# A change to a kernel

A Trainium2 kernel in raw Bass for eight cores. Each change is traced through the code before it is run; then its result is given, and at the end why.

## The inputs

The reference program's inputs, by name, type and shape, before any split over the cores:

~~~text
L0_attn_x: float32 [8, 2048, 1024]
L0_attn_Wq: float32 [1024, 1024]
L0_attn_Wk: float32 [1024, 1024]
L0_attn_Wv: float32 [1024, 1024]
L0_attn_Wo: float32 [1024, 1024]
L0_attn_Wd: float32 [1, 1024]
L0_attn_bd: float32 [1]
L0_attn_out_scale: float32 [1]
L0_ffn_kernel: float32 [1024, 1024]
L0_ffn_bias: float32 [1024]
L0_ffn_a: float32 [1024, 16]
L0_ffn_b: float32 [16, 1024]
L1_attn_W_write: float32 [1024, 1024]
L1_attn_W_read: float32 [1024, 1024]
L1_attn_decay: float32 []
L1_attn_log_alpha: float32 []
L1_ffn_W1: float32 [4096, 1024]
L1_ffn_b1: float32 [4096]
L1_ffn_W2: float32 [1024, 4096]
L1_ffn_b2: float32 [1024]
~~~

## The kernel

This version passes the check below. Parts that the changes do not touch are left out, as marked.

~~~python
import numpy as np
import ml_dtypes
import concourse.bass as bass
import concourse.mybir as mybir
from concourse.bass_utils import run_bass_kernel_spmd
F32 = mybir.dt.float32
BF16 = mybir.dt.bfloat16
FP8 = mybir.dt.float8e4
AF = mybir.ActivationFunctionType
ALU = mybir.AluOpType
AX = mybir.AxisListType
D = 1024
T = 2048
NC8 = 8
NT = 4
TS = 512
NCH = 16
DFF = 4096
NF = 32
CH = 2064
PAD = 16
NEG = -1.0e30
MAGIC = 12582912.0
QUN = 2.0 ** -9
EPS_LN = 1.0e-5
EPS_BN = 1.0e-5
EPS_LD = 1.0e-8
S_RX, S_CT, S_B1, S_IN = 0, 16, 80, 112
S_N = 128
class Waits:
    def __init__(self, eng):
        self.eng, self.had = eng, {}
    def wait_ge(self, sem, value):
        if value > self.had.get(sem.name, 0):
            self.had[sem.name] = value
            self.eng.wait_ge(sem, value)
SCORE0 = [(j, i) for j in range(NT) for i in range(4 * j, NCH)]
SCORE1 = [(j, i) for j in range(NT) for i in range(4 * j + 4)]
KA = 5
# ... lines 40 to 43 left out
MASK_TRI = {n: 1 + sum(i - 4 * j < 4 for j, i in SCORE0[:n]) for n, (j, i) in enumerate(SCORE0) if i - 4 * j < 4}
PASSES = [(0, 0, 7), (0, 1, 8), (1, 1, 7), (1, 0, 7)]
def ffn1_steps():
    out = []
    for n in range(7):
        out += [("p1", n)] + ([("r12", n - 1), ("p7", n - 1)] if n else []) + [("side", 2 * n), ("p5", n), ("p2", n)]
        out += ([("p4", n - 1)] if n else []) + [("side", 2 * n + 1), ("p6", n), ("p3", n)]
    out += [("p1", 7), ("r12", 6), ("p7", 6), ("side", 14), ("p5", 7), ("p6", 7), ("p4", 6), ("side", 15)]
    return out + [("p2", 7), ("p7", 7), ("side", 16), ("p3", 7), ("r12", 7), ("side", 17), ("p4", 7)]
# ... lines 53 to 57 left out
GP_ORDER = (4, 5, 6, 7, 0, 1, 2, 3)
GP_AT = {ec: n + 1 for n, ec in enumerate(GP_ORDER)}
KERN_AT = {("p7", 5): (0, 1), ("p2", 6): (2,), ("p3", 6): (3,), ("p7", 6): (4, 5), ("p3", 7): (6, 7)}
# ... lines 61 to 100 left out
HS_ORDER = [(0, s) for s in ("S1", "S2", "S3", "S4")] + [(u + 1, F2_NEXT[k]) for u, k in F2_STEPS if k in F2_NEXT and u < 3]
HS_AT = {g: n + 1 for n, g in enumerate(HS_ORDER)}
HS_READ = {"S1": "Y5", "S2": "X6", "S3": "X7", "S4": "Y3"}
UNIT_SLOT = [0, 1, 2, 3] * 4 + [0, 1, 2, 3, 6, 7] * 2 + [0, 1, 2, 3] + [4, 5, 3, 8] * 8
UNIT_FILL = [UNIT_SLOT[:u + 1].count(UNIT_SLOT[u]) for u in range(64)]
UNIT_PRIOR = [max((v for v in range(u) if UNIT_SLOT[v] == UNIT_SLOT[u]), default=None) for u in range(64)]
W1_RULE = {"S1": ("A21", "+", "A22"), "S2": ("S1", "-", "A11"), "S4": ("A12", "-", "S2"), "S3": ("A11", "-", "A21")}
W2_RULE = {"T1": ("B12", "-", "B11"), "T2": ("B22", "-", "T1"), "T4": ("B21", "-", "T2"), "T3": ("B22", "-", "B12")}
SUMS = {("w1", 0): [(s, k) for k in range(4) for s in ("S1", "S2", "S4", "S3")],
# ... lines 110 to 112 left out
SUM_UNIT = {("w1", 0): 0, ("w2", 0): 16, ("w1", 1): 32, ("w2", 1): 48}
def build_nc():
    nc = bass.Bass("TRN2", target_bir_lowering=False)
    ctx = []
    def din(name, shape, dt=F32):
        return nc.dram_tensor(name, shape, dt, kind="ExternalInput").ap()
# ... lines 119 to 122 left out
    WoT = din("WoT", [D, D])
# ... lines 124 to 137 left out
    out = nc.dram_tensor("out", [T, D], F32, kind="ExternalOutput").ap()
    res_d = nc.dram_tensor("res_d", [T, D], F32, kind="Internal").ap()
    w1_d = nc.dram_tensor("w1_d", [128, 28672], FP8, kind="Internal").ap()
    w2_d = nc.dram_tensor("w2_d", [128, 28672], FP8, kind="Internal").ap()
    bnc = nc.dram_tensor("bnc", [1, 16], F32, kind="Internal").ap()
    def held_until_end(cm):
        h = cm.__enter__()
        ctx.append(cm)
        return h
    def sb(name, shape, dt):
        return held_until_end(nc.sbuf_tensor(name, shape, dt))
    def sem(name):
        return held_until_end(nc.semaphore(name))
    def sems(name, n):
        return [sem(f"{name}{k}") for k in range(n)]
    XN = sb("XN", [128, NC8 * CH], BF16)
    V = sb("V", [128, NCH * 1024], BF16)
    R = [sb(f"R{k}", [128, 8192], BF16) for k in range(6)]
    P = sb("P", [128, NCH * 512], BF16)
    XR = sb("XR", [128, 4096], F32)
    ident = sb("identS", [128, 128], BF16)
    MC = sb("MC", [128, 1024], F32)
    MS, CV = MC[:, 0:512], MC[:, 512:1024]
# ... lines 161 to 165 left out
    pb = [held_until_end(nc.psum_tensor(f"pb{k}", [128, 512], F32)) for k in range(8)]
# ... lines 167 to 169 left out
    PF = P.ap().bitcast(F32)
    ncol = [0]
    def cols(n=1):
        a = ncol[0]
        ncol[0] += n
        assert ncol[0] <= 208
        return col[:, a:a + n]
    c_eps, c_eld, c_mh = cols(), cols(), cols()
    st = [cols(12) for _ in range(2)]
    mv = [cols(2) for _ in range(3)]
    lnv = [cols() for _ in range(3)]
    rs = [cols() for _ in range(3)]
    r1 = [cols() for _ in range(3)]
    nm = [cols() for _ in range(3)]
# ... lines 184 to 195 left out
    osc = small[:, S_IN + 1:S_IN + 2]
    ldb_c = [cols(16), logit, ldt]
    XN3 = XN.ap().rearrange("p (a c) -> p a c", a=NC8)
    def xn(dc, t0, n):
        a = dc * CH + PAD + t0
        return XN[:, a:a + n]
    def xkey(dc, i):
        a = dc * CH + PAD - 1 + 128 * i
        return XN[:, a:a + 128]
    def xn_cols(c):
        return XN3[:, :, PAD + 128 * c:PAD + 128 * c + 128]
    def rows(w, k, n=1):
        if n == 1:
            return bass.AP(w.tensor, k * 128 * D, [[D, 128], [1, D]])
        return bass.AP(w.tensor, k * 128 * D, [[D, 128], [128 * D, n], [1, D]])
    def half_rows(w, k, a, n):
        if n == 1:
            return bass.AP(w.tensor, k * 128 * D + a, [[D, 128], [1, 512]])
        return bass.AP(w.tensor, k * 128 * D + a, [[D, 128], [128 * D, n], [1, 512]])
    def spread(w):
        return bass.AP(w.tensor, 0, [[0, 128], [1, D]])
    def wsq(r, k, a, n):
        return r[:, k * 1024 + a:k * 1024 + a + n]
    xr = [XR[:, 1024 * k:1024 * k + 1024] for k in range(4)]
    xna = [xnat[:, 0:1024], xnat[:, 1024:2048]]
    wdr = PF[:, 0:1024]
    wdj = P[:, 6144:7168]
    Wvo, Wf, G = R[2], R[2], R[5]
    wvo_part = [Rf[5][:, 512 * dc:512 * dc + 512] for dc in range(8)]
    Wp = XR.ap().bitcast(BF16)
    kqf = [Rf[3][:, 0:2048], Rf[3][:, 2048:4096], Rf[4][:, 0:2048], Rf[4][:, 2048:4096]]
    aTs = [xnat[32 * q:32 * q + 16, 0:1024] for q in range(4)]
    bms = [xnat[32 * q:32 * q + 16, 1024:2048] for q in range(4)]
    ngm = A8.ap().bitcast(BF16)
    identF, wmc = PF[:, 1024:1152], PF[:, 1152:1280]
    mask = [Rf[0][:, 512 * k:512 * k + 512] for k in range(3)]
    Bc = Rf[0][:, 1536:2048]
    DT = Rf[0][:, 2048:2560]
    b0r = Rf[0][:, 2560:3584]
    NG = R[0][:, 7168:7680]
# ... lines 236 to 240 left out
    def halves(r):
        return r.rearrange("p (h k c) -> p h k c", h=2, k=4)
    def quad(r):
        return r.rearrange("p (k c) -> p k c", k=4)
# ... lines 245 to 248 left out
    def w7_blk(g, name):
        at = {"A11": (0, 0), "A21": (0, 512), "A12": (1, 0), "A22": (1, 512), "S3": (0, 512), "T3": (0, 512)}
        if name[0] in "AB" or name in at:
            src = R[3 * (1 - g)] if name[0] in "AS" else R[3 * (1 - g) + 1]
            h, c = at.get(name) or {"B11": (0, 0), "B12": (0, 512), "B21": (1, 0), "B22": (1, 512)}[name]
            return halves(src.ap())[:, h, :, c:c + 512]
        return quad(w7_sum[g, name])
# ... lines 256 to 258 left out
    def w7_kept(step, n):
        i = {"p1": 0, "p2": 0, "p6": 1, "p3": 1, "p5": 2, "p7": 2}[step]
        return w7_tmp[0 if n % 2 == 0 else 1 if n < 4 else 2][i]
    def w7_out(step, n):
        m, hf = {"p2": (0, 0), "p3": (0, 512), "p4": (4, 0), "p7": (4, 512)}[step]
        return wsq(G if n >= 4 else Wp, n % 4 + m, hf, 512)
    def vc(c, hf):
        return V[:, c * 1024 + hf * 512:c * 1024 + hf * 512 + 512]
    def pt(i, a, n):
        return P[:, i * 512 + a:i * 512 + a + n]
# ... lines 269 to 271 left out
    def unit_place(u):
        n, blk = u % 16, u // 32
        k, i = divmod(n, 4)
        if u // 16 % 2 == 0:
            h, dc = i // 2, k + 4 * (i % 2)
            src = bass.AP(W1T.tensor, 128 * dc * DFF + 2048 * blk + 1024 * h, [[DFF, 128], [1, 1024]])
            return src, R8[5][:, 8192 * h + 1024 * dc:8192 * h + 1024 * dc + 1024]
        f = 2 * k + i % 2 + 8 * (i // 2)
        return rows(W2T, 16 * blk + f), R8[0][:, 1024 * f:1024 * f + 1024]
    def w1_piece(name, k):
        at = {"A11": 0, "A12": 1, "A21": 2, "S3": 2, "A22": 3}
        if name in at:
            return w1k[:, at[name], k, :]
        a = 4096 * {"S1": 0, "S2": 1, "S4": 2}[name] + 1024 * k
        return R8[2][:, a:a + 1024]
    def w2_piece(name, k):
        at = {"B11": (0, 0), "B12": (0, 512), "T3": (0, 512), "B21": (1, 0), "B22": (1, 512)}
        if name in at:
            h, c = at[name]
            return w2k[:, h, k, :].rearrange("p (f c) -> p f c", f=2)[:, :, c:c + 512]
        a = 4096 * {"T1": 0, "T2": 1, "T4": 2}[name] + 1024 * k
        return R8[1][:, a:a + 1024].rearrange("p (f c) -> p f c", f=2)
    Xs = XR.ap().bitcast(BF16).rearrange("p (n k c) -> p n k c", n=4, k=4)
    def x_blk(p, kh, th):
        a = PAD + TS * (2 * p + th)
        return XN3[:, 4 * kh:4 * kh + 4, a:a + TS]
# ... lines 298 to 302 left out
    def h_blk(u, th, kh):
        a = 256 * u + 128 * th
        return Hv[:, 8 * kh:8 * kh + 8, a:a + 128]
    stash = [(w1_d, 0, R8[5]), (w1_d, 16384, R8[2]), (w2_d, 0, R8[0]), (w2_d, 16384, R8[1])]
    def stash_ap(i, k):
        d, a, o = stash[i]
        n = 4096 if a == 0 else 3072
        return bass.AP(d.tensor, a + n * k, [[28672, 128], [1, n]]), o[:, n * k:n * k + n]
    d_small, d_ident, d_wd, d_b2, d_tab1, d_lora = (sem(f"d_{k}") for k in ("small", "ident", "wd", "b2", "tab1", "lora"))
    d_wvo = sems("d_wvo", 8)
    d_wol = sems("d_wol", 2)
# ... lines 314 to 323 left out
    d_out = sems("d_out", 8)
    d_put = sems("d_put", 4)
    d_get = sems("d_get", 4)
    m_wvo, m_turn, m_v0, m_w7, m_max, m_lora, m_gp = (sem(f"m_{k}") for k in ("wvo", "turn", "v0", "w7", "max", "lora", "gp"))
    m_s0, m_o0, m_v1, m_s1, m_pv, m_f1, m_f2 = (sem(f"m_{k}") for k in ("s0", "o0", "v1", "s1", "pv", "f1", "f2"))
    a_part, a_wvo, a_ln, a_land, a_v0, a_dec, a_w7, a_gp = (
        sem(f"a_{k}") for k in ("part", "wvo", "ln", "land", "v0", "dec", "w7", "gp"))
    a_mask, a_tab, a_tr, a_stat, a_v1, a_unit, a_keep, a_relu = (
        sem(f"a_{k}") for k in ("mask", "tab", "tr", "stat", "v1", "unit", "keep", "relu"))
    v_cst, v_wvo, v_pad, v_st, v_ag, v_nm, v_lgt, v_dec, v_ws, v_w7, v_idf, v_kq0, v_kq, v_mask, v_tab, v_p0, v_wf = (
        sem(f"v_{k}") for k in ("cst", "wvo", "pad", "st", "ag", "nm", "lgt", "dec", "ws", "w7", "idf", "kq0", "kq", "mask", "tab",
                                "p0", "wf"))
    v_o0, v_ad, v_p1, v_pv, v_thr, v_unit, v_xs, v_b1, v_plus, v_hs, v_y = (
        sem(f"v_{k}") for k in ("o0", "ad", "p1", "pv", "thr", "unit", "xs", "b1", "plus", "hs", "y"))
    v_sum = {("w1", 0): sem("v_w1s0"), ("w2", 0): sem("p_w2s0"), ("w1", 1): sem("v_w1s1"), ("w2", 1): sem("v_w2s1")}
    p_b0, p_b2, p_thr = (sem(f"p_{k}") for k in ("b0", "b2", "thr"))
    def sum_done(w, blk, name, k):
        if (name, k) in SUMS[w, blk]:
            return v_sum[w, blk], SUMS[w, blk].index((name, k)) + 1
        return v_unit, SUM_UNIT[w, blk] + 4 * k + 4
    def w7_ready(g, name):
        if name[0] in "ST":
            return v_ws, 8 * g + W7_SUMS.index(name) + 1
        return (d_qk if g else d_wp)[int(name in ("A12", "A22", "B21", "B22"))], 32
    def w7_done(g, dc, hf):
        n = 4 * g + dc % 4
        step = {(0, 0): "p2", (0, 1): "p3", (1, 0): "p4", (1, 1): "p7"}[dc // 4, hf]
        return (a_w7, W7_ACT["p4", n]) if step == "p4" else (v_w7, W7_DVE[step, n])
    def w1_ready(e, name, k):
        if e == 3:
            return d_get[1 if name in ("S1", "S2", "S4") else 0], 64
        return sum_done("w1", PASSES[e][1], name, k)
    def w2_ready(e, name, k):
        if e == 3:
            return d_get[3 if name in ("T1", "T2", "T4") else 2], 64
        return sum_done("w2", PASSES[e][1], name, k)
    def turned(c):
        return d_turn[c % 2], 16 * (c // 2 + 1)
    def h_ready(e, f, th):
        return a_relu, RELU_AT[e, f, th]
    bank = {}
    def tensor(t):
        w = Waits(t)
        ring = [0]
        held = [None] * 8
        def take(name, sem, value):
            b = ring[0] % 8
            ring[0] += 1
            if held[b]:
                w.wait_ge(*held[b])
            held[b] = (sem, value)
            bank[name] = b
            return b
        def turn(c):
            b = take(("turn", c), a_land, c + 1)
            o = xna[c % 2]
            w.wait_ge(v_nm, c + 1)
            w.wait_ge(d_ident, 16)
            for dc in range(NC8):
                i = t.transpose(pbB[b][:, dc * 128:(dc + 1) * 128], o[:, dc * 128:(dc + 1) * 128], ident[:, :])
            i.then_inc(m_turn, 1)
        def wvo_product(b, dc, hf, k, first, last):
            i = t.matmul(pb[b][:, :], wsq(R[0], k, dc * 128, 128), wsq(R[1], k, hf * 512, 512),
                         start=(k == first), stop=(k == last))
            if k == last:
                i.then_inc(m_wvo, 1)
        bs = [take(("part", dc), a_part, dc + 1) for dc in range(8)]
        for k in range(KA):
            w.wait_ge(d_wvo[k], 32)
            for dc in range(8):
                wvo_product(bs[dc], dc, 1, k, 0, KA - 1)
        bs = []
        w.wait_ge(d_wol[0], 16)
        for dc in range(8):
            bs.append(take(("wvo", dc, 0), a_wvo, dc + 1))
            for k in range(2):
                wvo_product(bs[dc], dc, 0, k, 0, 7)
        w.wait_ge(d_wol[1], 16)
        for dc in range(8):
            for k in range(2, KA):
                wvo_product(bs[dc], dc, 0, k, 0, 7)
        for k in range(KA, 8):
            w.wait_ge(d_wvo[k], 32)
            for dc in range(8):
                wvo_product(bs[dc], dc, 0, k, 0, 7)
        for dc in range(8):
            b = take(("wvo", dc, 1), v_wvo, dc + 1)
            for k in range(KA, 8):
                wvo_product(b, dc, 1, k, KA, 7)
            if dc in (4, 6):
                turn((dc - 4) // 2)
        def v0(c, hf):
            b = take(("v0", c, hf), a_v0, V0_AT[c, hf])
            w.wait_ge(a_land, c + 1)
            for dc in range(8):
                w.wait_ge(v_wvo if hf else a_wvo, dc + 1)
                i = t.matmul(pb[b][:, :], xn(dc, 128 * c, 128), wsq(Wvo, dc, hf * 512, 512),
                             start=(dc == 0), stop=(dc == 7))
            i.then_inc(m_v0, 1)
# ... lines 423 to 426 left out
        X, Y, Z = {}, {}, {}
        for step, n in W7_STEPS:
# ... lines 429 to 437 left out
            if step == "p4":
                w.wait_ge(v_w7, W7_DVE["p7", n])
            if step == "p3":
                w.wait_ge(a_w7, W7_ACT["p5", n])
# ... lines 442 to 450 left out
        def gproj(j):
            for n, ec in enumerate(GP_ORDER):
# ... lines 453 to 459 left out
                if j == 0 and n == 1:
                    b = take("max", v_kq0, 11)
                    w.wait_ge(v_idf, 1)
                    w.wait_ge(v_kq0, 10)
                    t.transpose(pb[b][:, 0:128], wmc, identF).then_inc(m_max, 1)
        gproj(0)
        for j in range(NT):
# ... lines 467 to 482 left out
            for m in range(4):
                c = 4 * j + m
                bs = [take(("o0", c, hf), v_o0, 2 * c + hf + 1) for hf in range(2)]
                for hf in range(2):
                    for d in range(8):
                        w.wait_ge(v_wf, 2 * d + hf + 1)
                        t.matmul(pb[bs[hf]][:, :], xn(d, 128 * c, 128), wsq(Wf, d, hf * 512, 512),
                                 start=(d == 0), stop=False)
                    for i_ in range(c, NCH):
                        w.wait_ge(v_p0, S0_AT[j, i_])
                        w.wait_ge(a_v0, V0_AT[i_, hf])
                        i = t.matmul(pb[bs[hf]][:, :], pt(i_, 128 * m, 128), vc(i_, hf),
# ... lines 495 to 507 left out
            for i_ in range(4 * j + 4):
                k = i_ - 4 * j
                off = 128 * k if k > 0 else 0
                b = take(("s1", j, i_), v_p1, S1_AT[j, i_])
                w.wait_ge(v_pad, 8)
                for ec in range(8):
                    i = t.matmul(pb[b][:, 0:TS - off], xkey(ec, i_), xn(ec, TS * j + off, TS - off),
# ... lines 515 to 525 left out
        def f1_product(e, b, name, n, rhs, first, last):
            for k in range(4):
                w.wait_ge(*w1_ready(e, name, k))
                i = t.matmul(pb[b][:, :], w1_piece(name, k)[:, 128 * n:128 * n + 128], rhs[:, k, :],
                             start=(first and k == 0), stop=(k == 3), skip_group_check=not (first and last))
            i.then_inc(m_f1, 1)
        def f1_seven(e, p):
            X, Y, Z = {}, {}, {}
# ... lines 534 to 559 left out
        def f1_eight(e, p):
            for f in range(16):
                for th in range(2):
                    b = take(("f1", e, f, th), a_relu, RELU_AT[e, f, th])
                    for dc in range(8):
                        w.wait_ge(*w1_ready(e, "A11", dc % 4))
                        a = 8192 * (f // 8) + 1024 * dc + 128 * (f % 8)
                        i = t.matmul(pb[b][:, :], R8[5][:, a:a + 128], xn(dc, TS * (2 * p + th), TS),
                                     start=(dc == 0), stop=(dc == 7))
                    i.then_inc(m_f1, 1)
# ... lines 570 to 601 left out
    def vector(v):
        w = Waits(v)
        def ln_stats(n, buf):
            a, b = n % 2, n % 3
            w.wait_ge(v_ag, n - 1)
            v.bn_stats(st[a][:, 0:6], buf[:, 0:512]).then_inc(v_st, 1)
        def ln_stats2(n, buf):
            a, b = n % 2, n % 3
            v.bn_stats(st[a][:, 6:12], buf[:, 512:1024]).then_inc(v_st, 1)
            w.wait_ge(v_st, 2 * n + 2)
            v.bn_aggr(mv[b], st[a]).then_inc(v_ag, 1)
        def ln_norm(n, buf):
            b = n % 3
            w.wait_ge(a_ln, 2 * n + 2)
            v.tensor_scalar(xna[n % 2], buf, mv[b][:, 0:1], rs[b], ALU.subtract, ALU.mult).then_inc(v_nm, 1)
        def ln0_a(c):
            w.wait_ge(d_x[c % 4], 16 * (c // 4 + 1))
            ln_stats(c, xr[c % 4])
            ln_stats2(c, xr[c % 4])
        def ln0_b(c):
            w.wait_ge(m_turn, c - 1)
            w.wait_ge(v_lgt, c - 1)
            ln_norm(c, xr[c % 4])
        def ln0_logit(c):
            w.wait_ge(d_wd, 16)
            w.wait_ge(v_nm, c + 1)
            w.wait_ge(v_lgt, c)
            v.scalar_tensor_tensor(wdj, xna[c % 2], 1.0, wdr, ALU.mult, ALU.mult,
                                   accum_out=logit[:, c:c + 1]).then_inc(v_lgt, 1)
        v.memset(c_eps, EPS_LN)
        v.memset(c_eld, EPS_LD)
        v.memset(c_q, QUN)
        v.memset(c_mh, -0.5).then_inc(v_cst, 1)
        w.wait_ge(a_dec, 1)
        v.tensor_scalar_add(gam, eg, 1.0).then_inc(v_dec, 1)
        w.wait_ge(v_dec, 1)
        v.reciprocal(gam, gam).then_inc(v_dec, 1)
        for dc in range(NC8):
            v.memset(XN[:, dc * CH:dc * CH + PAD], 0.0).then_inc(v_pad, 1)
        def wvo_sum(dc):
            w.wait_ge(m_wvo, 17 + dc)
            w.wait_ge(a_part, dc + 1)
            w.wait_ge(d_small, 16)
            v.scalar_tensor_tensor(wsq(Wvo, dc, 512, 512), pb[bank["wvo", dc, 1]][:, :], osc, wvo_part[dc],
                                   ALU.mult, ALU.add).then_inc(v_wvo, 1)
        ln0_a(0)
        ln0_a(1)
        ln0_b(0)
        ln0_b(1)
        for dc in range(4):
            wvo_sum(dc)
        ln0_a(2)
        for dc in range(4, 8):
            wvo_sum(dc)
        ln0_logit(0)
        ln0_b(2)
        for c in range(3, NCH):
            ln0_a(c)
            ln0_logit(c - 2)
            ln0_b(c)
        ln0_logit(NCH - 2)
        ln0_logit(NCH - 1)
        def w7_sum_made(g, name):
            x, op, y = W7_RULE[name]
            if g == 1:
                w.wait_ge(m_v0, 32)
                w.wait_ge(m_turn, NCH)
            w.wait_ge(*w7_ready(g, x))
            w.wait_ge(*w7_ready(g, y))
            w.wait_ge(v_wvo, 8)
            v.tensor_tensor(w7_blk(g, name), w7_blk(g, x), w7_blk(g, y),
                            ALU.add if op == "+" else ALU.subtract).then_inc(v_ws, 1)
        def w7_plus(step, n):
            w.wait_ge(m_w7, W7_AT[step, n])
            w.wait_ge(a_w7, W7_ACT[{"p2": "p1", "p3": "p6", "p7": "p5"}[step], n])
            w.wait_ge(a_dec, 2)
            x = {"p2": "z", "p3": "y", "p7": "x"}[step]
            v.scalar_tensor_tensor(w7_out(step, n), pb[bank["w7" + x, n]][:, :], 1.0 / 32.0 if n >= 4 else alp,
                                   w7_kept(step, n), ALU.mult, ALU.add).then_inc(v_w7, 1)
        def kern_max(k):
            w.wait_ge(d_kn[k // 2], 16)
            v.reduce_max(wmx[:, k:k + 1], kqf[k // 2][:, 1024 * (k % 2):1024 * (k % 2) + 1024], axis=AX.X,
                         apply_absolute_value=True).then_inc(v_kq0, 1)
        def kern_step(k):
            w.wait_ge(v_kq0, 13)
            v.tensor_scalar(kqf[k], kqf[k], r0, MAGIC, ALU.mult, ALU.add).then_inc(v_kq, 1)
            w.wait_ge(v_kq, 2 * k + 1)
            v.tensor_scalar(kqf[k], kqf[k], -MAGIC, s0, ALU.add, ALU.mult).then_inc(v_kq, 1)
        w.wait_ge(v_lgt, NCH)
        for name in W7_SUMS:
            w7_sum_made(0, name)
        for step, n in W7_STEPS:
            if step in ("p7", "p2", "p3"):
                w7_plus(step, n)
            if (step, n) == ("p3", 0):
                w.wait_ge(v_lgt, NCH)
                v.tensor_scalar(ldt, logit, small[:, S_IN:S_IN + 1], None, ALU.add).then_inc(v_dec, 1)
                w7_sum_made(1, "T1")
            if (step, n) == ("p3", 1):
                w.wait_ge(a_dec, 5)
                v.tensor_scalar_add(ldt, ldt, 1.0).then_inc(v_dec, 1)
                w.wait_ge(v_dec, 4)
                v.reciprocal(ldt, ldt).then_inc(v_dec, 1)
            if (step, n) == ("p7", 1):
                w7_sum_made(1, "S1")
                w7_sum_made(1, "S2")
            if (step, n) == ("p3", 2):
                w.wait_ge(a_dec, 6)
                w.wait_ge(d_small, 16)
                for j in range(3):
                    v.tensor_tensor(ldb_c[j], ld, small[:, S_CT + 16 * j:S_CT + 16 * j + 16],
                                    ALU.mult).then_inc(v_dec, 1)
                w7_sum_made(1, "T2")
            if (step, n) == ("p7", 2):
# ... lines 716 to 720 left out
            if (step, n) == ("p7", 4):
                w.wait_ge(m_w7, W7_AT["p4", 3])
                w.wait_ge(d_ident, 16)
                v.tensor_copy(identF, ident[:, :]).then_inc(v_idf, 1)
            if (step, n) in KERN_AT:
                for k in KERN_AT[step, n]:
                    kern_max(k)
        w.wait_ge(v_kq0, 8)
        v.reduce_max(wmx[:, 8:9], wmx[:, 0:8], axis=AX.X).then_inc(v_kq0, 1)
        w.wait_ge(v_kq0, 9)
        v.tensor_copy(wmc, bass.AP(wmx.tensor, wmx.offset + 8, [wmx.ap[0], [0, 128]])).then_inc(v_kq0, 1)
        def mask_tri(n):
            if n not in MASK_TRI:
                return
            j, i = SCORE0[n]
            k = i - 4 * j
            m, wd, u0 = n % 3, 128 * (k + 1), 384 - 128 * k
            w.wait_ge(d_tab0, 32)
            w.wait_ge(v_p0, n - 2)
            v.scalar_tensor_tensor(mask[m][:, 0:wd], DT[:, u0:u0 + wd], ld[:, i:i + 1], NG[:, u0:u0 + wd],
                                   ALU.mult, ALU.add).then_inc(v_mask, 1)
        w.wait_ge(m_max, 1)
        v.reduce_max(wmr, pb[bank["max"]][:, 0:128], axis=AX.X).then_inc(v_kq0, 1)
        w.wait_ge(v_kq0, 11)
        v.tensor_scalar_mul(s0, wmr, 1.0 / 7.0).then_inc(v_kq0, 1)
        w.wait_ge(v_kq0, 12)
        v.reciprocal(r0, s0).then_inc(v_kq0, 1)
        kern_step(0)
        mask_tri(0)
# ... lines 750 to 754 left out
        def unit_end(lag, *after):
            while begun[0] - ended[0] > lag:
                u = ended[0]
                ended[0] += 1
                w.wait_ge(a_unit, u + 1)
                for a in after:
                    w.wait_ge(*a)
                v.tensor_scalar(unit_place(u)[1], stage[UNIT_SLOT[u]], 2.0 * QUN, QUN, ALU.min, ALU.subtract,
                                saturate=False).then_inc(v_unit, 1)
        def unit_step(n, hi, *after):
            for _ in range(n):
                if begun[0] < hi:
                    begun[0] += 1
                unit_end(1, *after)
# ... lines 769 to 781 left out
        def x_sum(p, n, *after):
            x, y = {1: (x_blk(p, 0, 1), x_blk(p, 0, 0)), 2: (x_blk(p, 1, 1), Xs[:, 0]),
                    3: (x_blk(p, 1, 1), x_blk(p, 0, 1)), 4: (x_blk(p, 1, 0), Xs[:, 1])}[n]
            if n % 2 == 0:
                w.wait_ge(v_xs, 4 * p + n // 2)
            for a in after:
                w.wait_ge(*a)
            v.tensor_tensor(Xs[:, n - 1], x, y, ALU.subtract).then_inc(v_xs, 1)
        for j in range(NT):
            for i in range(4 * j, NCH):
# ... lines 792 to 865 left out
            for m in range(4):
                c = 4 * j + m
                for hf in range(2):
                    w.wait_ge(m_pv, 2 * c + hf + 1)
                    w.wait_ge(p_b2, c + 1)
                    o = rbuf[c][:, hf * 512:hf * 512 + 512]
                    v.tensor_tensor(o, pb[bank["pv", c, hf]][:, :], o, ALU.add).then_inc(v_pv, 1)
                if j == 2:
                    unit_step((2, 2, 1, 1)[m], 16, (m_gp, 32))
# ... lines 875 to 883 left out
            if j == 2:
                unit_end(0, (m_gp, 32))
        w.wait_ge(d_small, 16)
        v.tensor_scalar(b1h, b1h, 1.0 / QUN, None, ALU.mult).then_inc(v_b1, 1)
        def f1_plus(e, step, n):
            x, i = {"p7": ("x", 2), "p2": ("z", 0), "p3": ("y", 1)}[step]
            w.wait_ge(m_f1, F1_AT[e, step, n])
            w.wait_ge(a_keep, KEEP_AT[e, i, n])
            o = tmp[n % 2][i]
            v.tensor_tensor(o, pb[bank["f1" + x, e, n]][:, :], o, ALU.add).then_inc(v_plus, 1)
        def h_sum(e, u, name):
            hv = {k: a.rearrange("p (a c) -> p a c", a=8) for k, a in hs.items()}
# ... lines 896 to 908 left out
        def f2(e, side):
# ... lines 910 to 913 left out
            for s, (u, k) in enumerate(F2_STEPS):
# ... lines 915 to 923 left out
                y = yrow[c][:, 512 * hf:512 * hf + 512]
                v.tensor_tensor(y, pb[bank["f2", e, u, k[0]]][:, :], y, ALU.add).then_inc(v_y, 1)
                y_at[c, hf] = at + s + 1
                if k in F2_NEXT and u < 3:
                    h_sum(e, u + 1, F2_NEXT[k])
                side(s)
        def f1_seven(e, side):
            for step, n in F1_STEPS:
                if step in ("p7", "p2", "p3"):
                    f1_plus(e, step, n)
                if step == "side":
                    side(n)
# ... lines 936 to 938 left out
        def side(s):
            if s < 24 and s % 3 < 2:
                unit_step(1, 48, read1, (d_put[0], 64))
            if s == 24:
                unit_end(0, read1, (d_put[0], 64))
# ... lines 944 to 960 left out
    def scalar(s):
        w = Waits(s)
        s.dma_start(small[:, :], small_in).then_inc(d_small, 16)
        s.dma_start(ident[:, :], ident_in).then_inc(d_ident, 16)
        def read_bank(o, name, done, scale=None):
            b = pb[bank[name]][:, :]
            i = s.copy(o, b) if scale is None else s.activation(o, b, AF.Copy, scale=scale)
            i.then_inc(done, 1)
        def ln_scale(n):
            b = n % 3
            w.wait_ge(v_ag, n + 1)
            w.wait_ge(v_cst, 1)
            s.activation(lnv[b], mv[b][:, 1:2], AF.Ln, bias=c_eps).then_inc(a_ln, 1)
            w.wait_ge(a_ln, 2 * n + 1)
            s.activation(rs[b], lnv[b], AF.Exp, scale=-0.5).then_inc(a_ln, 1)
        def land(c):
            w.wait_ge(m_turn, c + 1)
            w.wait_ge(v_pad, 8)
            s.copy(xn_cols(c), pbB[bank["turn", c]].rearrange("p (a c) -> p a c", a=NC8)).then_inc(a_land, 1)
        w.wait_ge(d_small, 16)
        s.activation(eg, small[:, S_IN + 2:S_IN + 3], AF.Exp, scale=-1.0).then_inc(a_dec, 1)
        s.activation(alp, small[:, S_IN + 3:S_IN + 4], AF.Exp).then_inc(a_dec, 1)
        w.wait_ge(v_dec, 2)
        s.activation(lg, gam, AF.Ln).then_inc(a_dec, 1)
        w.wait_ge(a_dec, 3)
        s.activation(rx, small[:, S_RX:S_RX + 16], AF.Exp, scale=lg).then_inc(a_dec, 1)
        for dc in range(8):
            w.wait_ge(m_wvo, dc + 1)
            read_bank(wvo_part[dc], ("part", dc), a_part, osc)
        for dc in range(8):
            w.wait_ge(m_wvo, 9 + dc)
            read_bank(wsq(Wvo, dc, 0, 512), ("wvo", dc, 0), a_wvo, osc)
            if dc in (3, 5):
                ln_scale((dc - 3) // 2)
        land(0)
        land(1)
        ln_scale(2)
        for c, hf in V0_STEPS:
            if c and hf and c + 1 < NCH:
                land(c + 1)
                if c + 2 < NCH:
                    ln_scale(c + 2)
            w.wait_ge(m_v0, V0_AT[c, hf])
            read_bank(vc(c, hf), ("v0", c, hf), a_v0)
        w.wait_ge(a_dec, 2)
        w.wait_ge(v_nm, NCH)
        w.wait_ge(v_lgt, NCH)
        for step, n in W7_STEPS:
            if step in ("p1", "p5", "p6", "p4"):
                w.wait_ge(m_w7, W7_AT[step, n])
                b = pb[bank["w7y" if step == "p5" else "w7x", n]][:, :]
                if step != "p4" and n >= 2:
                    w.wait_ge(v_w7, W7_DVE[{"p1": "p2", "p6": "p3", "p5": "p7"}[step], n - 2])
                s.activation(w7_out(step, n) if step == "p4" else w7_kept(step, n), b, AF.Copy,
                             scale=1.0 / 32.0 if n >= 4 else alp).then_inc(a_w7, 1)
            if (step, n) == ("p1", 1):
                w.wait_ge(v_dec, 3)
                s.activation(ldt, ldt, AF.Exp, scale=-1.0).then_inc(a_dec, 1)
            if (step, n) == ("p1", 2):
                w.wait_ge(v_dec, 5)
                s.activation(ld, ldt, AF.Ln, bias=c_eld).then_inc(a_dec, 1)
        def mask_exp(n):
# ... lines 1023 to 1026 left out
            if n in MASK_TRI:
                wd = 128 * (i - 4 * j + 1)
                w.wait_ge(v_mask, MASK_TRI[n])
                s.activation(mask[m][:, 0:wd], mask[m][:, 0:wd], AF.Exp).then_inc(a_mask, 1)
            else:
                w.wait_ge(v_dec, 6 + j)
                w.wait_ge(d_tab0, 32)
                w.wait_ge(v_p0, n - 2)
                s.activation(mask[m], Bc, AF.Exp, bias=ldb_c[j][:, i:i + 1], scale=ld[:, i:i + 1]).then_inc(a_mask, 1)
        def gproj(j, side):
            for n, ec in enumerate(GP_ORDER):
                w.wait_ge(m_gp, 8 * j + n + 1)
                read_bank(g_sb[:, ec * 512:(ec + 1) * 512], ("gp", j, ec), a_gp)
                side(n)
# ... lines 1041 to 1044 left out
        def stat(n=1):
            for _ in range(n):
                u = stat_n[0]
                if u == 64:
                    return
                stat_n[0] += 1
                k = u % 4
                w.wait_ge(d_st[k], 16 * (u // 4 + 1))
                w.wait_ge(v_dec, 8)
                s.activation(st_slot[k], st_slot[k], AF.Abs, accum_out=wsum[:, u:u + 1]).then_inc(a_stat, 1)
        def unit_begin(n, hi):
            for _ in range(n):
                u = begun[0]
                if u == hi:
                    return
                begun[0] += 1
                buf = stage[UNIT_SLOT[u]]
                w.wait_ge(d_unit[UNIT_SLOT[u]], 16 * UNIT_FILL[u])
                w.wait_ge(v_thr, 3)
                s.activation(buf, buf, AF.Relu, bias=c_q,
                             scale=rq[:, u // 16 % 2:u // 16 % 2 + 1]).then_inc(a_unit, 1)
        for j in range(NT):
# ... lines 1067 to 1070 left out
            if j == 0:
                w.wait_ge(v_tab, 1)
                s.activation(MS, MS, AF.Exp).then_inc(a_tab, 1)
                w.wait_ge(d_tab1, 48)
                s.activation(CV, CV, AF.Exp, scale=lg).then_inc(a_tab, 1)
            for m in range(4):
                c = 4 * j + m
                n, buf = NCH + c, rbuf[c]
                ln_scale(n)
                w.wait_ge(v_nm, n + 1)
                w.wait_ge(v_ad, 2 * c + 2)
                s.activation(buf, buf, AF.Identity, bias=nm[n % 3], scale=r1[n % 3]).then_inc(a_tr, 1)
                stat(3)
            if j + 1 < NT:
# ... lines 1085 to 1104 left out
        def keep(e, step, n):
            x, i = {"p1": ("x", 0), "p5": ("y", 2), "p6": ("x", 1)}[step]
            w.wait_ge(m_f1, F1_AT[e, step, n])
            before = {0: (n - 2, 0), 1: (n - 2, 1), 2: (n + 6, 1)}[i]
            if n >= 2:
                w.wait_ge(a_relu, RELU_AT[(e,) + before])
            elif e:
                last = max(d for d in range(e) if PASSES[d][2] == 7)
                before = {0: (n + 6, 0), 1: (n + 6, 1), 2: (n + 14, 1)}[i]
                w.wait_ge(a_relu, RELU_AT[(last,) + before])
            s.copy(tmp[n % 2][i], pb[bank["f1" + x, e, n]][:, :]).then_inc(a_keep, 1)
        def relu(e, f, th, src):
            b = PASSES[e][1]
            w.wait_ge(v_b1, 1)
            s.activation(Hv[:, f, 512 * th:512 * th + 512], src, AF.Relu, scale=QUN ** -2,
                         bias=b1h[:, 16 * b + f:16 * b + f + 1]).then_inc(a_relu, 1)
# ... lines 1121 to 1143 left out
                relu(1, f, th, pb[bank["f1", 1, f, th]][:, :])
            if f < 11:
                unit_begin(2 - f % 2, 64)
        f1_seven(2)
        f1_seven(3)
    def gpsimd(g):
        w = Waits(g)
        for k in range(8):
            g.dma_start(wsq(R[0], k, 0, 1024), rows(Wv, k)).then_inc(d_wvo[k], 16)
            if k < KA:
                g.dma_start(wsq(R[1], k, 512, 512), half_rows(WoT, k, 512, 1)).then_inc(d_wvo[k], 16)
            else:
                g.dma_start(wsq(R[1], k, 0, 1024), rows(WoT, k)).then_inc(d_wvo[k], 16)
            if k == KA - 1:
                wo = R[1].rearrange("p (k c) -> p k c", k=8)
                g.dma_start(wo[:, 0:2, 0:512], half_rows(WoT, 0, 0, 2)).then_inc(d_wol[0], 16)
                g.dma_start(wo[:, 2:KA, 0:512], half_rows(WoT, 2, 0, KA - 2)).then_inc(d_wol[1], 16)
        w.wait_ge(d_x[3], 16)
        for k in range(2):
            g.dma_start(R[3][:, k * 4096:(k + 1) * 4096], rows(Ww, 4 * k, 4)).then_inc(d_wp[k], 16)
            g.dma_start(R[4][:, k * 4096:(k + 1) * 4096], rows(WrT, 4 * k, 4)).then_inc(d_wp[k], 16)
        w.wait_ge(m_wvo, 24)
        for k in range(2):
            g.dma_start(R[0][:, k * 4096:(k + 1) * 4096], rows(Wq, 4 * k, 4)).then_inc(d_qk[k], 16)
            g.dma_start(R[1][:, k * 4096:(k + 1) * 4096], rows(Wk, 4 * k, 4)).then_inc(d_qk[k], 16)
        w.wait_ge(m_w7, len(W7_STEPS))
# ... lines 1170 to 1173 left out
        def resid_load(c):
            if c < 6:
                w.wait_ge(v_wf, 16)
            else:
                w.wait_ge(d_ys[c % 6], 16 * (c // 6))
            g.dma_start(rbuf[c], rows(x_in, c)).then_inc(d_res[c % 6], 16)
        def resid_bias(c):
            w.wait_ge(d_res[c % 6], 16 * (c // 6 + 1))
            w.wait_ge(d_b0, 16)
            g.tensor_add(rbuf[c], rbuf[c], b0r).then_inc(p_b0, 1)
# ... lines 1184 to 1187 left out
        for j in range(NT):
# ... lines 1189 to 1205 left out
            if j == 2:
                w.wait_ge(d_thr, 32)
                g.tensor_scalar(gsr, gsr, 1.0 / (DFF * D), EPS_BN, ALU.mult, ALU.add).then_inc(p_thr, 1)
            for m in range(4):
                c = 4 * j + m
# ... lines 1211 to 1214 left out
        for n, (name, k) in enumerate(SUMS["w2", 0]):
# ... lines 1216 to 1219 left out
            g.tensor_tensor(w2_piece(name, k), w2_piece(x, k), w2_piece(y, k),
                            ALU.add if op == "+" else ALU.subtract, saturate=False).then_inc(v_sum["w2", 0], 1)
    def sync(s):
        w = Waits(s)
        def x_load(c):
            s.dma_start(xr[c % 4], rows(x_in, c)).then_inc(d_x[c % 4], 16)
# ... lines 1226 to 1230 left out
        x_load(3)
        s.dma_start(wdr, spread(Wd)).then_inc(d_wd, 16)
        for c in range(4, NCH):
            w.wait_ge(v_nm, c - 3)
            x_load(c)
        s.dma_start(ngm, negT[:, 512:1024]).then_inc(d_tab1, 16)
# ... lines 1237 to 1247 left out
        def stat_load(n=1):
            for _ in range(n):
# ... lines 1250 to 1253 left out
                if u < 4:
                    w.wait_ge(v_wf, 16)
                else:
                    w.wait_ge(a_stat, u - 3)
# ... lines 1258 to 1281 left out
        for j in range(NT):
            if j > 0:
                stat_load((NCH - 4 * j) // 2)
            for m in range(4):
                c = 4 * j + m
                w.wait_ge(v_nm, NCH + c + 1)
                s.dma_start_transpose(xn_cols(c), xna[c % 2]).then_inc(d_turn[c % 2], 16)
                stat_load(3)
# ... lines 1290 to 1301 left out
        def res_load(c):
            w.wait_ge(d_ys[c % 6], 16 * (c // 6 + 1))
            if c < 8:
                for k in range(10, NCH):
                    w.wait_ge(d_ys[k % 6], 16 * (k // 6 + 1))
                w.wait_ge(v_unit, 32)
            else:
                w.wait_ge(d_out[c % 8], 32)
            s.dma_start(yrow[c], rows(res_d, c)).then_inc(d_yl[c % 8], 16)
        def stash_store(i, k):
            o, src = stash_ap(i, k)
            g = (("w1", 0), ("w2", 0))[i // 2]
            w.wait_ge(v_sum[g], 16)
            s.dma_start(o, src).then_inc(d_put[i], 16)
        def stash_load(i):
            w.wait_ge(d_put[i], 64)
            for k in range(4):
                src, o = stash_ap(i, k)
                s.dma_start(o, src).then_inc(d_get[i], 16)
# ... lines 1321 to 1330 left out
        def store(e, s_n, u, k):
            row, hf = F2_GOES[k]
            c = 8 * PASSES[e][0] + 2 * u + row
            w.wait_ge(v_y, 28 * e + s_n + 1)
            s.dma_start(bass.AP(out.tensor, c * 128 * D + 512 * hf, [[D, 128], [1, 512]]),
                        yrow[c][:, 512 * hf:512 * hf + 512]).then_inc(d_out[c % 8], 16)
        def f2_stores(e, side):
            n = {}
            for s_n, (u, k) in enumerate(F2_STEPS):
                at = (u,) + F2_GOES[k]
                n[at] = n.get(at, 0) + 1
                if n[at] == (1 if F2_GOES[k] == (1, 0) else 2):
                    store(e, s_n, u, k)
                side(s_n)
        def side(s_n):
            if s_n in (7, 13, 20):
                c = 8 + 2 * (7, 13, 20).index(s_n)
                res_load(c)
                res_load(c + 1)
# ... lines 1350 to 1374 left out
    tab = np.empty((128, 2048), dtype=f)
# ... lines 1376 to 1395 left out
    def c(x):
        return np.ascontiguousarray(np.asarray(x, dtype=f))
    x = c(L0_attn_x)
    tab, neg, small = _tables()
# ... lines 1400 to 1433 left out
~~~

## The check

Each version is built for the chip and then run in the instruction-level simulator with its race detector on. The run must end, and the outputs must be finite and agree with the reference within bounds. A version can fail by a data race, a semaphore race, a deadlock, NaN or inf, wrong values, a read of memory that it has not written, or a refusal by the build. The simulator fills memory that was never written with NaN and refuses most reads of bytes that still belong to an earlier tile.

## Change 1, to the kernel above

~~~diff
--- before.py
+++ after.py
@@ -218,6 +218,7 @@
         return r[:, k * 1024 + a:k * 1024 + a + n]
     xr = [XR[:, 1024 * k:1024 * k + 1024] for k in range(4)]
     xna = [xnat[:, 0:1024], xnat[:, 1024:2048]]
+    xna0 = xna + [P[:, 4096:5120], P[:, 5120:6144]]
     wdr = PF[:, 0:1024]
     wdj = P[:, 6144:7168]
     Wvo, Wf, G = R[2], R[2], R[5]
@@ -330,8 +331,8 @@
         sem(f"a_{k}") for k in ("part", "wvo", "ln", "land", "v0", "dec", "w7", "gp"))
     a_mask, a_tab, a_tr, a_stat, a_v1, a_unit, a_keep, a_relu = (
         sem(f"a_{k}") for k in ("mask", "tab", "tr", "stat", "v1", "unit", "keep", "relu"))
-    v_cst, v_wvo, v_pad, v_st, v_ag, v_nm, v_lgt, v_dec, v_ws, v_w7, v_idf, v_kq0, v_kq, v_mask, v_tab, v_p0, v_wf = (
-        sem(f"v_{k}") for k in ("cst", "wvo", "pad", "st", "ag", "nm", "lgt", "dec", "ws", "w7", "idf", "kq0", "kq", "mask", "tab",
+    v_cst, v_part, v_wvo, v_pad, v_st, v_ag, v_nm, v_lgt, v_dec, v_ws, v_w7, v_idf, v_kq0, v_kq, v_mask, v_tab, v_p0, v_wf = (
+        sem(f"v_{k}") for k in ("cst", "part", "wvo", "pad", "st", "ag", "nm", "lgt", "dec", "ws", "w7", "idf", "kq0", "kq", "mask", "tab",
                                 "p0", "wf"))
     v_o0, v_ad, v_p1, v_pv, v_thr, v_unit, v_xs, v_b1, v_plus, v_hs, v_y = (
         sem(f"v_{k}") for k in ("o0", "ad", "p1", "pv", "thr", "unit", "xs", "b1", "plus", "hs", "y"))
@@ -341,6 +342,8 @@
         if (name, k) in SUMS[w, blk]:
             return v_sum[w, blk], SUMS[w, blk].index((name, k)) + 1
         return v_unit, SUM_UNIT[w, blk] + 4 * k + 4
+    def part_done(dc):
+        return (v_part if dc % 2 else a_part), dc // 2 + 1
     def w7_ready(g, name):
         if name[0] in "ST":
             return v_ws, 8 * g + W7_SUMS.index(name) + 1
@@ -376,7 +379,7 @@
             return b
         def turn(c):
             b = take(("turn", c), a_land, c + 1)
-            o = xna[c % 2]
+            o = xna0[c % 4]
             w.wait_ge(v_nm, c + 1)
             w.wait_ge(d_ident, 16)
             for dc in range(NC8):
@@ -387,25 +390,24 @@
                          start=(k == first), stop=(k == last))
             if k == last:
                 i.then_inc(m_wvo, 1)
-        bs = [take(("part", dc), a_part, dc + 1) for dc in range(8)]
+        bs = [take(("part", dc), *part_done(dc)) for dc in range(8)]
         for k in range(KA):
             w.wait_ge(d_wvo[k], 32)
             for dc in range(8):
                 wvo_product(bs[dc], dc, 1, k, 0, KA - 1)
         bs = []
-        w.wait_ge(d_wol[0], 16)
         for dc in range(8):
             bs.append(take(("wvo", dc, 0), a_wvo, dc + 1))
-            for k in range(2):
-                wvo_product(bs[dc], dc, 0, k, 0, 7)
-        w.wait_ge(d_wol[1], 16)
-        for dc in range(8):
-            for k in range(2, KA):
-                wvo_product(bs[dc], dc, 0, k, 0, 7)
+            wvo_product(bs[dc], dc, 0, KA - 1, KA - 1, 7)
+        for n in range(2):
+            w.wait_ge(d_wol[n], 16)
+            for dc in range(8):
+                for k in (2 * n, 2 * n + 1):
+                    wvo_product(bs[dc], dc, 0, k, KA - 1, 7)
         for k in range(KA, 8):
             w.wait_ge(d_wvo[k], 32)
             for dc in range(8):
-                wvo_product(bs[dc], dc, 0, k, 0, 7)
+                wvo_product(bs[dc], dc, 0, k, KA - 1, 7)
         for dc in range(8):
             b = take(("wvo", dc, 1), v_wvo, dc + 1)
             for k in range(KA, 8):
@@ -613,20 +615,21 @@
         def ln_norm(n, buf):
             b = n % 3
             w.wait_ge(a_ln, 2 * n + 2)
-            v.tensor_scalar(xna[n % 2], buf, mv[b][:, 0:1], rs[b], ALU.subtract, ALU.mult).then_inc(v_nm, 1)
+            v.tensor_scalar(xna[n % 2] if n >= NCH else xna0[n % 4], buf, mv[b][:, 0:1], rs[b], ALU.subtract, ALU.mult).then_inc(v_nm, 1)
         def ln0_a(c):
             w.wait_ge(d_x[c % 4], 16 * (c // 4 + 1))
             ln_stats(c, xr[c % 4])
             ln_stats2(c, xr[c % 4])
         def ln0_b(c):
-            w.wait_ge(m_turn, c - 1)
-            w.wait_ge(v_lgt, c - 1)
+            if c > 3:
+                w.wait_ge(m_turn, c - 3)
+                w.wait_ge(v_lgt, c - 3)
             ln_norm(c, xr[c % 4])
         def ln0_logit(c):
             w.wait_ge(d_wd, 16)
             w.wait_ge(v_nm, c + 1)
             w.wait_ge(v_lgt, c)
-            v.scalar_tensor_tensor(wdj, xna[c % 2], 1.0, wdr, ALU.mult, ALU.mult,
+            v.scalar_tensor_tensor(wdj, xna0[c % 4], 1.0, wdr, ALU.mult, ALU.mult,
                                    accum_out=logit[:, c:c + 1]).then_inc(v_lgt, 1)
         v.memset(c_eps, EPS_LN)
         v.memset(c_eld, EPS_LD)
@@ -638,33 +641,38 @@
         v.reciprocal(gam, gam).then_inc(v_dec, 1)
         for dc in range(NC8):
             v.memset(XN[:, dc * CH:dc * CH + PAD], 0.0).then_inc(v_pad, 1)
+        w.wait_ge(d_small, 16)
         def wvo_sum(dc):
             w.wait_ge(m_wvo, 17 + dc)
-            w.wait_ge(a_part, dc + 1)
-            w.wait_ge(d_small, 16)
+            w.wait_ge(*part_done(dc))
             v.scalar_tensor_tensor(wsq(Wvo, dc, 512, 512), pb[bank["wvo", dc, 1]][:, :], osc, wvo_part[dc],
                                    ALU.mult, ALU.add).then_inc(v_wvo, 1)
+        for dc in range(1, 8, 2):
+            w.wait_ge(m_wvo, dc + 1)
+            v.tensor_scalar(wvo_part[dc], pb[bank["part", dc]][:, :], osc, None, ALU.mult).then_inc(v_part, 1)
         ln0_a(0)
         ln0_a(1)
+        wvo_sum(0)
         ln0_b(0)
+        wvo_sum(1)
         ln0_b(1)
-        for dc in range(4):
-            wvo_sum(dc)
+        wvo_sum(2)
+        wvo_sum(3)
         ln0_a(2)
         for dc in range(4, 8):
             wvo_sum(dc)
-        ln0_logit(0)
         ln0_b(2)
         for c in range(3, NCH):
             ln0_a(c)
-            ln0_logit(c - 2)
+            ln0_logit(c - 3)
             ln0_b(c)
-        ln0_logit(NCH - 2)
-        ln0_logit(NCH - 1)
+        for c in range(NCH - 3, NCH):
+            ln0_logit(c)
         def w7_sum_made(g, name):
             x, op, y = W7_RULE[name]
             if g == 1:
                 w.wait_ge(m_v0, 32)
+            if g == 1 or name == "T4":
                 w.wait_ge(m_turn, NCH)
             w.wait_ge(*w7_ready(g, x))
             w.wait_ge(*w7_ready(g, y))
@@ -984,21 +992,23 @@
         s.activation(lg, gam, AF.Ln).then_inc(a_dec, 1)
         w.wait_ge(a_dec, 3)
         s.activation(rx, small[:, S_RX:S_RX + 16], AF.Exp, scale=lg).then_inc(a_dec, 1)
-        for dc in range(8):
+        for dc in range(0, 8, 2):
             w.wait_ge(m_wvo, dc + 1)
             read_bank(wvo_part[dc], ("part", dc), a_part, osc)
         for dc in range(8):
             w.wait_ge(m_wvo, 9 + dc)
             read_bank(wsq(Wvo, dc, 0, 512), ("wvo", dc, 0), a_wvo, osc)
-            if dc in (3, 5):
-                ln_scale((dc - 3) // 2)
+            if dc in (2, 4):
+                ln_scale((dc - 2) // 2)
         land(0)
         land(1)
         ln_scale(2)
         for c, hf in V0_STEPS:
             if c and hf and c + 1 < NCH:
+                if 4 <= c < NCH - 2:
+                    ln_scale(c + 2)
                 land(c + 1)
-                if c + 2 < NCH:
+                if c < 4:
                     ln_scale(c + 2)
             w.wait_ge(m_v0, V0_AT[c, hf])
             read_bank(vc(c, hf), ("v0", c, hf), a_v0)
@@ -1150,14 +1160,14 @@
         w = Waits(g)
         for k in range(8):
             g.dma_start(wsq(R[0], k, 0, 1024), rows(Wv, k)).then_inc(d_wvo[k], 16)
-            if k < KA:
+            if k < KA - 1:
                 g.dma_start(wsq(R[1], k, 512, 512), half_rows(WoT, k, 512, 1)).then_inc(d_wvo[k], 16)
             else:
                 g.dma_start(wsq(R[1], k, 0, 1024), rows(WoT, k)).then_inc(d_wvo[k], 16)
             if k == KA - 1:
                 wo = R[1].rearrange("p (k c) -> p k c", k=8)
                 g.dma_start(wo[:, 0:2, 0:512], half_rows(WoT, 0, 0, 2)).then_inc(d_wol[0], 16)
-                g.dma_start(wo[:, 2:KA, 0:512], half_rows(WoT, 2, 0, KA - 2)).then_inc(d_wol[1], 16)
+                g.dma_start(wo[:, 2:4, 0:512], half_rows(WoT, 2, 0, 2)).then_inc(d_wol[1], 16)
         w.wait_ge(d_x[3], 16)
         for k in range(2):
             g.dma_start(R[3][:, k * 4096:(k + 1) * 4096], rows(Ww, 4 * k, 4)).then_inc(d_wp[k], 16)
~~~

### Trace

1. The hunks, in order.
 - `xna0` adds two [128,1024] views, P columns 4096:5120 and 5120:6144, to the two slots of `xnat`.
 - `v_part` is a new semaphore, and `part_done(dc)` selects `v_part` (odd) or `a_part` (even) at `dc // 2 + 1`.
 - `turn` reads `xna0[c % 4]`. The first Wvo half starts at k=4, then does k=0..3, then 5..7.
 - `ln_norm`, `ln0_b` and `ln0_logit` use four slots. Vector takes the odd partial copies, and its LN/sum order changes. `T4` of group 0 gains `m_turn`.
 - Scalar takes the even copies, and its `ln_scale` places move.
 - Gpsimd loads row block 4 of WoT whole, and the second late load shrinks to blocks 2 and 3.

2. Names. The left-hand tuple now has 18 names: cst, part, wvo, pad, st, ag, nm, lgt, dec, ws, w7, idf, kq0, kq, mask, tab, p0, wf. The string tuple has the same 18 in that order, so no semaphore is shifted. One semaphore is added. The printed ones come to about 98 against the 256 on the core, of which some are reserved; the left-out allocations add to these.

3. Are the new slots legal and disjoint? P is bf16 with 8192 columns. `wdr = PF[:, 0:1024]` covers bf16 0:2048, `identF` and `wmc` cover 2048:2560, and `wdj` is 6144:7168. The slots at 4096:6144 touch none of these. PE transposes a bf16 slot against the bf16 `ident` into `pbB`, as with the old slots. Each slot is written by `ln_norm(2)` or `ln_norm(3)` before `turn(2)`, `turn(3)` under `v_nm` 3 and 4.

4. Partial copies. m_wvo runs 1..8 for parts 0..7. Scalar handles 0,2,4,6 and gives `a_part` 1..4. Vector handles 1,3,5,7 with `w.wait_ge(m_wvo, dc + 1)` and gives `v_part` 1..4. `part_done(0)` is a_part 1, `part_done(5)` is v_part 3, `part_done(7)` is v_part 4. Bank dc is retaken for ("wvo", dc, 0) under that pair, so PE does not overwrite a bank being read. Vector and scalar read different banks. The operand `osc` is a [128,1] column of `small`, covered by the moved d_small wait, and the tensor_scalar has one PSUM tensor input and an SBUF fp32 output. `wvo_sum` waits `part_done`, which also covers vector's own read-after-write of the odd parts.

5. Is block 4 of WoT present before use? Gpsimd now takes the else branch at k=4: `wsq(R[1], k, 0, 1024)` under d_wvo[4]. PE waited d_wvo[4] to 32 (Wv plus WoT) in the first part loop. Product k=4 has first=4, so start=True. Then n=0 waits d_wol[0] and does k=0,1; n=1 waits d_wol[1] and does 2,3; then 5,6,7 with stop and m_wvo at 7. All eight blocks are added once. The late load is [128,2,512] on both sides. Each group sits alone in its bank, so no second start clears another's bits.

6. The first-phase order as a possible cycle. Vector: odd parts, stats 0 and 1, sum 0, norm 0, sum 1, norm 1, sums 2,3, stats 2, sums 4..7, norm 2. Scalar: even parts, then the first halves with ln_scale(0) after dc=2 and ln_scale(1) after dc=4. These need v_ag 1 and 2, which vector gives before any `wvo_sum`; vector's odd parts need only m_wvo 8. Sum 0 needs m_wvo 17, for which PE needs a_wvo 1. At dc=4 the banks are: second half 4 in bank 4, turn(0) in bank 5, half 5 in 6, half 6 in 7, turn(1) in 0, half 7 in 1. Turn(0) needs v_nm 1, which follows sum 0 (m_wvo 17, already given). Turn(1) needs v_wvo 1 and v_nm 2; half 7 needs v_wvo 2. Vector provides these before sum 7 needs m_wvo 24. Norm 2 needs a_ln 6, after land(0) and land(1), which need m_turn 2. No cycle closes.

7. Loop trips. c=3: stats 3, logit 0, norm 3 into slot 3, its first use. c=4: stats 4 (x_load(4) needs v_nm 1), logit 1, norm 4 into slot 0 after m_turn 1 and v_lgt 1, so both readers of row block 0 are done. c=9: m_turn 6 means turn(5) is done, v_lgt 6 means logit(5), and slot 1 held 5. c=15: m_turn 12, v_lgt 12, slot 3 held 11. The tail does logits 13, 14, 15 from slots 1, 2, 3, unspoilt. `wdj` is still serialised by `v_lgt, c`.

8. Delaying the logits removes a v_nm wait before stats n. Does that expose mv or rs, which have three slots? bn_aggr(3) writes mv[0], read by norm 0. It first waits v_st 8 from bn_stats of block 3, issued after norm 0; the Trainium skill (VectorE page) says the next op does not start until the pipe empties, barring unwaited data visibility, and here a semaphore stands between. For rs, scalar's ln_scale(3) comes after land(2), which waits m_turn 3, itself behind v_nm 3. At c=4, ln_scale(6) follows land(4), behind v_nm 5, while rs[0] was read by norm 3 (v_nm 4). The rewritten column is free.

9. Scalar placement. Indices come out 0,1,2, then 3,4,5 at c=1,2,3 after the landing, then 6..15 at c=4..13 before it, so the `2 * n + 1` counts hold. At c=4, ln_scale(6) needs v_ag 7; vector reaches stats 6 after norm 5, needing a_ln 12 (given at c=3) and m_turn 2. Land(5) afterwards depends on v_nm 6, not on the stalled scalar. At c=13, ln_scale(15) needs norm 14: a_ln 30 (from c=12) and m_turn 11. No circular wait. V0_STEPS is left out; c in ascending order is what its uses imply.

10. Who reuses P 4096:6144 next? Scalar's W7 writes follow land(15), which waited m_turn 16, and v_lgt 16. Vector's sums wait v_lgt 16, covering logits; only group 0's T4 and all of group 1 wait `m_turn, NCH`. If another group-0 sum lay on these columns, turns 14 and 15 would be open to overwriting. `w7_sum` is left out, so this stays unproved; the line `if g == 1 or name == "T4":` fits T4 owning exactly those 2048 columns. That wait cannot hang, since turn(15) precedes PE's W7 work and needs only v_nm 16 and a free bank.

11. Second phase. For n >= 16 `ln_norm` returns to `xna[n % 2]`, matching the printed `dma_start_transpose(xn_cols(c), xna[c % 2])`. Among the turns, the last to read slots 0 and 1 are now 12 and 13, earlier than before, so nothing tightens on the side of the turns.

12. Weighing. Every printed count, slot and bank closes. The riskiest new access is `ln_norm` writing slots 2 and 3 inside P, against turns and the later W7 sum there. The first side is closed by `w.wait_ge(m_turn, c - 3)` and the second by the T4 wait, with the layout of `w7_sum` as the remaining doubt. The forecast is that the version passes.

Verdict before the run: it passes the check (chance of passing: 85 in 100).

### Result

The version passed the check.

## Why change 1 passed

A near version failed with a data race:

~~~text
RaceCondition: Single-core race (core 0)
WRITE(P) without proper synchronization with prior op READ(P) which is PE instruction #457, but this WRITE is only synchronized with PE instructions through #456.
Prior Instruction I-588 :  PE Matmult out=[dt.bfloat16@pb1_set:[[1024, 128], [1, 128]]] in=[dt.bfloat16@identS_set:[[128, 128], [1, 128]], dt.bfloat16@P_set+4096:[[8192, 128], [1, 128]]] start_tensor_calc=True stop_tensor_calc=True is_transpose=True tile_size=(128, 128) tile_position=(0, 0) 
[cut]
~~~

From that version to this one:

~~~diff
--- before.py
+++ after.py
@@ -673,4 +673,5 @@
             if g == 1:
                 w.wait_ge(m_v0, 32)
+            if g == 1 or name == "T4":
                 w.wait_ge(m_turn, NCH)
             w.wait_ge(*w7_ready(g, x))
~~~

The change puts row blocks 2, 6, 10, 14 and 3, 7, 11, 15 into P columns 4096:6144, which vector's W7 sums may reuse.

Before group 0's sums vector waits `v_lgt` at 16, which covers the logit reads but not PE's reads. Its best knowledge of PE is indirect. `ln_norm(15)` waits for `ln_scale(15)`, which scalar issues after `land(13)`, hence after `turn(13)`. `turn(14)` and `turn(15)` stay open.

The line that closes this is `if g == 1 or name == "T4":` over `w.wait_ge(m_turn, NCH)`. The near version made that wait for group 1 alone. Its message has a WRITE(P) ordered only through PE #456, against PE #457, a transpose reading `P_set+4096`. That is the first 128 columns of slot 2, likely `turn(14)`. The printed part of the message does not name the writer. That it is T4, or a sum that vector makes after T4's wait, follows from the one added condition; `w7_sum`, which would show which, is left out.

The rule comes from the message and the code: a write must be ordered after another engine's read of the same bytes, and a count that an engine other than the reading one raises, here `v_lgt`, does not do it unless that engine had already waited, directly or through others, for the read. The earlier kernel turned from `xnat` alone, so none of its turns read P.

On a chip. No chip run of this version is shown, and a pass in the simulator leaves that open.

The trace in hindsight. Step 10 decided it: turns 14 and 15 were the open reads, and the T4 line closes them.

Step 8 rests partly on false support: "the next op does not start until the pipe empties". The VectorE page adds that a next op that is not held starts earlier. The code closes it: `bn_aggr(3)` follows norm 2, which waits `a_ln` 6; `ln_scale(2)` follows `land(1)`, so `m_turn` 2 and `v_nm` 2.

Recounted and right: 18 names, 98 printed semaphores, the banks of step 6, and the trips of step 7.

Step 10's T4 placement and PE order, and step 9's use of V0_STEPS, rested on left-out lines. The near run settles that the T4 wait is needed; it does not print T4's extent. Step 10's "If another group-0 sum lay on these columns" is too wide: a sum that vector makes after T4 already stands behind T4's wait, so only an earlier one would be open.

To carry over. When a change moves a rotating buffer into memory that a later phase reuses, list every engine that reads the new slots and check that the next writer waits for the last read of each, here PE's transposes as well as vector's logits.
